# A change to a kernel

A Trainium2 kernel in Tile for eight cores. Each change is traced through the code before it is run; then its result is given, and at the end why.

## The inputs

From the reference program:

~~~python
kernel_name = 'mk_adaln_ffn_d1_seqx_r4_936328'
_drawn_inputs = setup_float32
def setup_float32(seed: int=0):
    np.random.seed(seed)
    _w = jnp.asarray
    def _rec_inputs():
        import jax
        import jax.numpy as jnp
        _rk = jax.random.key(0)
        x = -1.394e-06 + 0.9999 * jax.random.normal(jax.random.fold_in(_rk, 1), (16, 256, 512), jnp.float32)
        _lenS = 256 - jax.random.randint(jax.random.fold_in(_rk, 7), (16,), 0, max(1, 256 // 4) + 1, jnp.int32)
        _lenS2 = 256 - jax.random.randint(jax.random.fold_in(_rk, 8), (16,), 0, max(1, 256 // 4) + 1, jnp.int32)
        cond_2048 = -0.00499425 + 1.0058 * jax.random.normal(jax.random.fold_in(_rk, 11), (16, 512), jnp.float32)
        return (x, cond_2048)
    x, cond_2048 = _rec_inputs()
    def _L0_cond_setup():
        import jax, jax.numpy as jnp
        import numpy as np
        B, T, D = (16, 128, 512)
        key = jax.random.key(0)
        k0, k1, k2, k3 = jax.random.split(key, 4)
        scale = 1.0 / np.sqrt(D)
        return {'initial_state': jax.random.normal(k0, (B, D), jnp.float32), 'inputs': jax.random.normal(k1, (B, T, D), jnp.float32), 'W_ih': jax.random.normal(k2, (D, 3 * D), jnp.float32) * scale, 'W_hh': jax.random.normal(k3, (D, 3 * D), jnp.float32) * scale, 'b_ih': jnp.zeros((3 * D,), jnp.float32), 'b_hh': jnp.zeros((3 * D,), jnp.float32)}
    _L0_cond_all = _L0_cond_setup()
    _L0_cond_in = {k: v for k, v in _L0_cond_all.items() if k in ('W_ih', 'W_hh', 'b_ih', 'b_hh')}
    del _L0_cond_all
    def _L0_ffn_setup():
        import jax, jax.numpy as jnp
        import numpy as np
        TOP_K = 2
        key = jax.random.key(0)
        ks = jax.random.split(key, 5)
        B, T, D, E, H = (4, 512, 512, 8, 352)
        s = 1.0 / np.sqrt(D)
        sh = 1.0 / np.sqrt(H)
        return {'x': jax.random.normal(ks[0], (B, T, D), dtype=jnp.float32), 'Wg': jax.random.normal(ks[1], (E, D), dtype=jnp.float32) * s, 'W1': jax.random.normal(ks[2], (E, H, D), dtype=jnp.float32) * s, 'W2': jax.random.normal(ks[3], (E, H, D), dtype=jnp.float32) * s, 'W3': jax.random.normal(ks[4], (E, D, H), dtype=jnp.float32) * sh}
    _L0_ffn_all = _L0_ffn_setup()
    _L0_ffn_in = {k: v for k, v in _L0_ffn_all.items() if k in ('Wg', 'W1', 'W2', 'W3')}
    del _L0_ffn_all
    return {'x': x, 'cond_2048': cond_2048, 'L0_cond_W_ih': _L0_cond_in['W_ih'], 'L0_cond_W_hh': _L0_cond_in['W_hh'], 'L0_cond_b_ih': _L0_cond_in['b_ih'], 'L0_cond_b_hh': _L0_cond_in['b_hh'], 'L0_ffn_Wg': _L0_ffn_in['Wg'], 'L0_ffn_W1': _L0_ffn_in['W1'], 'L0_ffn_W2': _L0_ffn_in['W2'], 'L0_ffn_W3': _L0_ffn_in['W3']}
def setup_float32(seed=0):
    import zlib
    import numpy as np
    out = dict(_drawn_inputs(seed))
    spreads = {'L0_cond_b_ih': (0.0, 0.1), 'L0_cond_b_hh': (0.0, 0.323)}
    factors = {'cond_2048': 3.616}
    for name, (base, spread) in spreads.items():
        noise = np.random.default_rng([zlib.crc32(name.encode()), seed]).standard_normal(out[name].shape)
        drawn = base * np.exp(spread * noise) if base else spread * noise
        out[name] = jnp.asarray(drawn.astype(out[name].dtype))
    for name, factor in factors.items():
        out[name] = (out[name] * factor).astype(out[name].dtype)
    return out
def setup_inputs():
    return {k: jnp.asarray(v).astype(jnp.bfloat16) for k, v in setup_float32(0).items()}
~~~

## The kernel

This version passes the check below. Parts that the changes do not touch are left out, as marked.

~~~python
import concourse.bass as bass
import concourse.tile as tile
from concourse import mybir
from concourse.libnrt import PhysicalAddress, get_dma_mask_from_physical, logical_to_physical_core_id
from concourse.masks import make_identity
ACT = mybir.ActivationFunctionType
OP = mybir.AluOpType
F32 = mybir.dt.float32
BF = mybir.dt.bfloat16
L = 8
C = 32
NB = 2
NC = NB * C
PASSES = 3
M = L // 2
RING = 8
EA = 5
CAP = 256
# ... lines 19 to 22 left out
def kernel(tc: tile.TileContext, ins: dict, outs: list) -> None:
# ... lines 24 to 30 left out
    with tc.sbuf_pool(name="const", bufs=1) as cp, tc.sbuf_pool(name="work", bufs=2) as wp:
# ... lines 32 to 74 left out
        for lo in range(2):
            late(nc.sync.dma_start(out=xres[lo * 64:(lo + 1) * 64, :, :], in_=xv[:, lo:L:2, :]))
        ident = cp.tile([128, 128], BF, name="ident")
        make_identity(nc, ident[:])
        ones = cp.tile([128, 1], BF, name="ones")
        nc.vector.memset(ones[:], 1.0)
        iota8 = cp.tile([128, 8], F32, name="iota8")
        nc.gpsimd.iota(iota8[:], pattern=[[1, 8]], base=0, channel_multiplier=0,
                       allow_small_or_imprecise_dtypes=True)
        iota8e = cp.tile([128, 8], F32, name="iota8e")
        nc.gpsimd.iota(iota8e[:], pattern=[[CAP, 8]], base=0, channel_multiplier=0,
                       allow_small_or_imprecise_dtypes=True)
# ... lines 87 to 94 stand in the diff
                       allow_small_or_imprecise_dtypes=True)
        allone = cp.tile([128, 128], BF, name="allone")
        nc.gpsimd.memset(allone[:], 1.0)
        before = cp.tile([128, 128], BF, name="before")
        nc.gpsimd.affine_select(out=before[:], in_=allone[:], compare_op=OP.is_gt, fill=0.0, base=0,
                                pattern=[[1, 128]], channel_multiplier=-1)
        pcol = cp.tile([128, 8], F32, name="pcol")
        nc.gpsimd.memset(pcol[:], 1.0)
        nc.gpsimd.affine_select(out=pcol[:], in_=pcol[:], compare_op=OP.is_ge, fill=0.0, base=0,
                                pattern=[[-16, 8]], channel_multiplier=1)
        nc.gpsimd.affine_select(out=pcol[:], in_=pcol[:], compare_op=OP.is_ge, fill=0.0, base=15,
                                pattern=[[16, 8]], channel_multiplier=-1)
        mod16 = cp.tile([128, 8, 16], F32, name="mod16")
        prow = cp.tile([128, 8, 16], F32, name="prow")
        nc.gpsimd.iota(mod16[:], pattern=[[0, 8], [1, 16]], base=0, channel_multiplier=0,
                       allow_small_or_imprecise_dtypes=True)
        pmod = cp.tile([128, 1], F32, name="pmod")
        nc.gpsimd.iota(pmod[:], pattern=[[0, 1]], base=0, channel_multiplier=1,
                       allow_small_or_imprecise_dtypes=True)
        pdiv = cp.tile([128, 8], F32, name="pdiv")
        psum16 = cp.tile([128, 1], F32, name="psum16")
        nc.vector.tensor_tensor(out=pdiv[:], in0=pcol[:], in1=iota8[:], op=OP.mult)
# ... lines 117 to 122 stand in the diff
        hgr = [cp.tile([128, CAP + 1, 4], BF, name=f"hg{i}") for i in range(RING)]
        gidx = [cp.tile([128, 129], mybir.dt.uint16, name=f"gidx{i}") for i in range(2)]
        for t in gidx:
            nc.gpsimd.memset(t[:, 128:129], 0)
        pr = cp.tile([128, 2, 4], F32, name="pr")
        cidx = [cp.tile([128, 2, 2, 8], mybir.dt.uint16, name=f"cidx{i}") for i in range(3)]
        cnt = cp.tile([1, 16], mybir.dt.int32, name="cnt")
# ... lines 130 to 136 stand in the diff
        for t in yv:
            nc.gpsimd.memset(t[:], 0.0)
        negid = cp.tile([128, 128], BF, name="negid")
        nc.vector.tensor_scalar(out=negid[:], in0=ident[:], scalar1=-1.0, scalar2=None, op0=OP.mult)
        fin = cp.tile([128, 4, NB, C], BF, name="fin")
        hsx = [cp.tile([128, 4, NB, 34], BF, name=f"hsx{i}") for i in range(2)]
        for i in range(2):
            nc.vector.memset(hsx[i][:], 0.0)
        ha = cp.tile([128, 2, L, NC], BF, name="ha")
        hb = cp.tile([128, 2, L, NC], BF, name="hb")
        hh = [ha, hb]
# ... lines 148 to 151 left out
        with tc.psum_pool(name="ps0", bufs=1) as ps0, tc.psum_pool(name="ps1", bufs=4) as ps1:
# ... lines 153 to 156 left out
            for kt in range(4):
                nc.vector.tensor_copy(out=bhn[:, kt, :], in_=stp[:, 28 + kt:29 + kt].to_broadcast([128, NC]))
            nc.vector.tensor_copy(out=wgt[:], in_=stp[:, 32:64].rearrange("p (e k) -> p k e", k=4))
            for i in range(2):
                nc.vector.tensor_copy(out=hsx[i][:, :, :, 1], in_=stp[:, 0:8].rearrange("p (b k) -> p k b", k=4))
# ... lines 162 to 171 left out
        def hs(k):
            return hh[k // 2][:, k % 2].rearrange("p l n -> p (l n)")
        pxg = tc.psum_pool(name="psx", bufs=1)
        px = pxg.__enter__()
        sm = px.tile([128, 512], F32, name="sm")
        lists = px.tile([128, 512], F32, name="lists")
        bank = [px.tile([128, 512], F32, name=f"bank{i}") for i in range(6)]
        for t in bank[0:3]:
            nc.vector.memset(t[:, CAP:2 * CAP], 0.0)
        gate = {(g, X): bank[i][:, 0:2 * NC].rearrange("p (m n) -> p m n", m=2)
                for i, (g, X) in enumerate((g, X) for g in "rnz" for X in range(2))}
        def score(j):
            cols = slice((j + 2) % 4 * 128, (j + 2) % 4 * 128 + 128)
# ... lines 185 to 194 stand in the diff
                dst = hs4[:, j * 128:(j + 1) * 128, 2 * X:2 * X + 2].rearrange("p n k -> p k n")
                if engs[X] is nc.scalar:
                    nc.scalar.copy(out=dst, in_=src)
                else:
                    engs[X].tensor_copy(out=dst, in_=src)
        rt = {}
        def route1(hf, ve):
# ... lines 202 to 214 stand in the diff
            rp = sm[:, 32 + hf * 16:48 + hf * 16].rearrange("p (j e) -> p j e", e=8)
            nc.tensor.matmul(rp, lhsT=before[:], rhs=oo[:], start=True, stop=False, skip_group_check=True)
            nc.tensor.matmul(rp[:, 1, :], lhsT=allone[:], rhs=oo[:, 0, :], start=False, stop=True, skip_group_check=True)
# ... lines 218 to 257 stand in the diff
            for w, (h, e0, e1) in enumerate(parts):
                if h != hf:
                    continue
                yo = wp.tile([128, 4], F32, name="yo")
                ve.tensor_scalar(out=yo[:], in0=sof, scalar1=1.0 - CAP * e0, scalar2=None, op0=OP.add)
                if e1 - e0 < 8:
                    inside = wp.tile([128, 4], F32, name="inside")
# ... lines 265 to 284 stand in the diff
                                    data=hs4[:, hf * 256:hf * 256 + 256, :].rearrange("p n k -> p (n k)").bitcast(F32).rearrange("p (n k) -> p n k", k=2),
                                    idxs=gidx[hf][:, e * 16:e * 16 + 17], i_know_this_is_slow=True)
        why = "a count of at most CAP tokens, at least one after the max with 1"
        pn = [nc.tensor.shape_register(i) for i in range(16)]
        pg = [nc.tensor.shape_register(16 + i) for i in range(16)]
        an = [nc.scalar.shape_register(i) for i in range(16)]
        a2 = [nc.scalar.shape_register(16 + i) for i in range(8)]
        ay = [nc.scalar.shape_register(24 + i) for i in range(8)]
        cv = {}
        def counts(hf):
            _, v = nc.values_load_multi_w_load_instructions(
                cnt[0:1, hf * 8:hf * 8 + 8], engines=[mybir.EngineType.PE, mybir.EngineType.Activation], min_val=1, max_val=CAP,
                skip_runtime_bounds_check_because=why)
            nc.tensor.move_shape(pn[hf * 8:hf * 8 + 4], [[(1, c)] for c in v[0:4]])
            nc.tensor.move_shape(pg[hf * 8:hf * 8 + 4], [[(4, c)] for c in v[0:4]])
            nc.tensor.move_shape(pn[hf * 8 + 4:hf * 8 + 8], [[(1, c)] for c in v[4:8]])
            nc.tensor.move_shape(pg[hf * 8 + 4:hf * 8 + 8], [[(4, c)] for c in v[4:8]])
            for q in range(0, 8, 4):
                nc.scalar.move_shape(an[hf * 8 + q:hf * 8 + q + 4], [[(1, c)] for c in v[q:q + 4]])
            cv[hf] = v
        def counts2(hf):
            v = cv[hf]
            for q in range(0, 8, 4):
                nc.scalar.move_shape(a2[q:q + 4], [[(1, c), (CAP, 2)] for c in v[q:q + 4]])
                nc.scalar.move_shape(ay[q:q + 4], [[(4, c), (1, 2)] for c in v[q:q + 4]])
        if True:
            def one_step(prev, cur, l):
                with tc.manual_schedule(engines={mybir.EngineType.PE, mybir.EngineType.Activation, mybir.EngineType.DVE}):
                    step(prev, cur, l)
            def step(prev, cur, l):
                def hk(k):
                    if l == 0:
                        return prev[:, k, :, 1:33]
                    return hh[k // 2][:, k % 2, l - 1, :]
                def hold(X):
                    if l == 0:
                        return prev[:, 2 * X:2 * X + 2, :, 1:33]
                    return hh[X][:, :, l - 1, :].rearrange("p k (b c) -> p k b c", b=NB)
                def hnew(X):
                    if cur is fin:
                        return fin[:, 2 * X:2 * X + 2, :, :]
                    if l < L - 1:
                        return hh[X][:, :, l, :].rearrange("p k (b c) -> p k b c", b=NB)
                    return cur[:, 2 * X:2 * X + 2, :, 2:34]
                cell(hk, hold, hnew, lambda m: gi[:, m:m + 2, l, :])
            def cell(hk, hold, hnew, gin):
                ps = gate
                def inject(gname, X):
                    m0 = {"r": 0, "z": 4, "n": 8}[gname]
                    src = bhn[:, 2 * X:2 * X + 2, :] if gname == "n" else gin(m0 + 2 * X)
                    nc.tensor.matmul(ps[gname, X], lhsT=ident[:], rhs=src, start=True, stop=False, skip_group_check=True)
                def mm(gname, X, ks):
                    m0 = {"r": 0, "z": 4, "n": 8}[gname] + 2 * X
                    for mi in range(2):
                        for k in ks:
                            nc.tensor.matmul(ps[gname, X][:, mi, :],
                                             lhsT=whh_s[:, k, (m0 + mi) * 128:(m0 + mi + 1) * 128],
                                             rhs=hk(k), start=False, stop=False, skip_group_check=True)
# ... lines 343 to 362 left out
                for X in range(2):
                    for nm in ("r", "z", "zc", "u", "n", "v", "w"):
                        T[nm, X] = wp.tile([128, 2, NC], BF, name=f"{nm}{X}")
# ... lines 366 to 369 left out
                def f4(a):
                    return a.rearrange("p k (b c) -> p k b c", b=NB)
                def umul(X):
                    nc.vector.tensor_tensor(out=T["u", X][:], in0=ps["n", X], in1=T["r", X][:], op=OP.mult)
                def uadd(X):
                    nc.vector.tensor_tensor(out=T["u", X][:], in0=T["u", X][:], in1=gin(8 + 2 * X), op=OP.add)
                def vmul(X):
                    nc.vector.tensor_tensor(out=f4(T["v", X][:]), in0=f4(T["z", X][:]), in1=hold(X), op=OP.mult)
                def wmul(X):
                    nc.vector.tensor_tensor(out=T["w", X][:], in0=T["zc", X][:], in1=T["n", X][:], op=OP.mult)
# ... lines 380 to 399 left out
            def ends():
                for X in range(2):
                    nc.gpsimd.tensor_copy(out=hh[X][:, :, L - 1, :].rearrange("p k (b c) -> p k b c", b=NB),
                                          in_=hsx[0][:, 2 * X:2 * X + 2, :, 2:34])
            def differ(e0, e1, n):
                d = wp.tile([128, 4, NB, C], BF, name="d")
                d2 = wp.tile([128, 4, NB, C], BF, name="d2")
                q2 = wp.tile([128, 4, NB, C], BF, name="q2")
                chk = sm[0:1, 256:256 + n * NB].rearrange("p (b c) -> p b c", b=NB)
                for X in range(2):
                    ks = slice(2 * X, 2 * X + 2)
                    nc.vector.tensor_tensor(out=d[:, ks, :, 0:n], in0=e1(X), in1=e0(X), op=OP.subtract)
                    nc.vector.tensor_tensor(out=d2[:, ks, :, 0:n], in0=d[:, ks, :, 0:n], in1=d[:, ks, :, 0:n], op=OP.mult)
                    for k in range(2):
                        nc.scalar.activation(out=q2[:, 2 * X + k, :, 0:n], in_=e1(X)[:, k], func=ACT.Square, scale=TOL ** 0.5)
# ... lines 415 to 423 stand in the diff
            for p in range(PASSES):
                for l in range(L):
                    one_step(hsx[(p + 1) % 2], hsx[p % 2], l)
            spread(0, (nc.gpsimd, nc.gpsimd))
            ends()
# ... lines 429 to 452 stand in the diff
                with tc.For_i(0, 2, 1) as rnd:
                    more = nc.values_load(ci[:], min_val=0, max_val=1)
                    with tc.For_i(0, more * (1 + rnd * (C - PASSES - 2)), 1):
                        nc.vector.tensor_copy(out=st, in_=hsx[0][:, :, :, 1:33])
                        with tc.For_i(0, L, 1) as l:
                            cell(lambda k: st[:, k], lambda X: st[:, 2 * X:2 * X + 2], lambda X: st[:, 2 * X:2 * X + 2],
                                 lambda m: gi[:, m:m + 2, bass.ds(l, 1), :].rearrange("p m l n -> p m (l n)"))
# ... lines 460 to 483 stand in the diff
        evp = evg.__enter__()
        wq = tc.sbuf_pool(name="moew", bufs=3, reuse_waits="tile")
        mp = wq.__enter__()
        every = [evp.tile([128, 8, 512], BF, name=f"every{j}") for j in range(4)]
        if True:
            ccg = tc.collective(replica_groups=[list(range(8))], shared_outs=[t[:] for t in every], sems=4)
            cc = ccg.__enter__()
            ov = out[:, :, :].rearrange("(r b) (c l) d -> (b c) r l d", r=8, l=L)
            def send(js):
                for arm in tc.SwitchCoreId([mybir.EngineType.Pool, mybir.EngineType.SP], n=256):
                    rank = arm.logical % 8
                    first = arm.logical - rank
                    phys = [logical_to_physical_core_id(first + r, arm.pa.node_id) for r in range(8)]
                    for j in js:
                        if rank:
                            to = PhysicalAddress.from_phys(phys[0])
                            cc.remote_dma(every[j][:, rank, :], every[j][:, 0, :], remote_sem=cc.sems[j], local_sem=None,
                                          pid=to.pnc, routing_id=to.rid,
                                          dma_engine_mask=get_dma_mask_from_physical(arm.pa.phys, phys[0]))
                        else:
                            if j == 0:
                                cc.wait_entry_barrier(synchronizes=[every[0][:]])
                            got = sum(bin(get_dma_mask_from_physical(p, phys[0])).count("1") for p in phys[1:])
                            cc.wait_inc(cc.sems[j], got, acquire=[every[j][:]])
                            for lo in range(2):
                                nc.sync.dma_start(out=ov[:, :, (2 * j + M) % L + lo, :], in_=every[j][lo * 64:(lo + 1) * 64, :, :])
            hg, gs = {}, {}
            abt = [t[:].rearrange("p (w n) -> p w n", w=2) for t in bank[0:3]]
            gyt = [t[:].rearrange("p (w n) -> p w n", w=2) for t in bank[3:6]]
            turnc = [0]
            def gy():
                turnc[0] += 1
                return gyt[turnc[0] % 3]
# ... lines 517 to 523 stand in the diff
                    ab = abt[t]
                    for w, wt in enumerate((w1t, w2t)):
                        for k in range(4):
                            nc.tensor.matmul(ab[:, w, :].shape_from_register(pn[i]),
                                             lhsT=wt[:, k, e * 352 + h0:e * 352 + h0 + 128],
                                             rhs=hgr[i % RING][:, 0:CAP, k].shape_from_register(pg[i]),
                                             start=(k == 0), stop=(k == 3), skip_group_check=True)
# ... lines 531 to 537 stand in the diff
                    y = gy()
                    for mi in range(2):
                        m = 2 * m2 + mi
                        for t, h0 in enumerate((0, 128, 256)):
                            nc.tensor.matmul(y[:, mi, :].shape_from_register(pn[i]),
                                             lhsT=w3t[:, e * 3 + t, m * 128:(m + 1) * 128],
                                             rhs=gs[i][:, t, :].shape_from_register(pn[i]),
                                             start=(t == 0), stop=(t == 2), skip_group_check=True)
                    nc.scalar.activation(
                        out=place(hf, e)[:, :, 2 * m2:2 * m2 + 2].rearrange("p s k -> p k s").shape_from_register(ay[e]),
                        in_=y.shape_from_register(a2[e]), func=ACT.Copy)
            gts = {}
            def pick(w):
                gts[w] = mp.tile([128, 2, 2, 128, 4], BF, name="gt")
                nc.gpsimd.indirect_copy(out=gts[w][:].rearrange("p a c n k -> p (a c n) k").bitcast(F32),
                                        data=yv[w][:].bitcast(F32), idxs=cidx[w][:].rearrange("p j c s -> p (j c s)"),
                                        i_know_this_is_slow=True)
            def merge(j, w, a, b, dif, first=True):
                if first and dif:
                    nc.tensor.matmul(b[:], lhsT=ident[:], rhs=xres[:, (j + 2) % 4, :], start=True, stop=False, skip_group_check=True)
                for k in range(4):
                    blk = slice(k * 128, (k + 1) * 128)
                    y0, y1 = (gts[w][:, j % 2, c, :, k] for c in range(2))
                    if dif:
                        nc.tensor.matmul(a[:, blk], lhsT=y0, rhs=negid[:], start=first and k == 0, stop=False, skip_group_check=True)
                        nc.tensor.matmul(b[:, blk], lhsT=y0, rhs=ident[:], start=False, stop=False, skip_group_check=True)
                        nc.tensor.matmul(a[:, blk], lhsT=y1, rhs=ident[:], start=False, stop=False, skip_group_check=True)
                    else:
                        nc.tensor.matmul(a[:, blk], lhsT=y0, rhs=ident[:], start=first and k == 0, stop=False, skip_group_check=True)
                        nc.tensor.matmul(b[:, blk], lhsT=y1, rhs=ident[:], start=first and k == 0, stop=False, skip_group_check=True)
            def finish(j, a, b, how):
                o = every[j][:, 0, :]
                t0 = mp.tile([128, 512], BF, name="t0")
                t1 = mp.tile([128, 512], BF, name="t1")
                p0, p1 = pr[:, 0, j:j + 1], pr[:, 1, j:j + 1]
                if how == "sep":
                    nc.scalar.activation(out=t1[:], in_=b[:], func=ACT.Copy, scale=p1)
                    nc.vector.scalar_tensor_tensor(out=t0[:], in0=a[:], scalar=p0, in1=xres[:, (j + 2) % 4, :], op0=OP.mult, op1=OP.add)
                    nc.vector.tensor_tensor(out=o, in0=t0[:], in1=t1[:], op=OP.add)
                    return
                nc.scalar.copy(out=t0[:], in_=b[:])
                if how == "act":
                    nc.scalar.activation(out=t1[:], in_=a[:], func=ACT.Copy, scale=p1)
# ... lines 581 to 624 stand in the diff
                merge(3, 2, bank[0], bank[1], True, False)
                finish(2, lists, sm, "sep")
                finish(3, bank[0], bank[1], "dif")
            send((2, 3))
            ccg.__exit__(None, None, None)
        pxg.__exit__(None, None, None)
        wq.__exit__(None, None, None)
        evg.__exit__(None, None, None)
~~~

## The check

Each version is built for the chip and then run in the instruction-level simulator with its race detector on. The run must end, and the outputs must be finite and agree with the reference within bounds. A version can fail by a data race, a semaphore race, a deadlock, NaN or inf, wrong values, a read of memory that it has not written, or a refusal by the build. The simulator fills memory that was never written with NaN and refuses most reads of bytes that still belong to an earlier tile. Tile gives a tile its slot at its first write; tiles of one tag take their slots in the order in which the code first writes them, while other ready work may be reordered; a deadlock over slots is found when the kernel is built.

## Change 1, to the kernel above

~~~diff
--- before.py
+++ after.py
@@ -87,8 +87,8 @@
         iotac = cp.tile([128, 128], BF, name="iotac")
         nc.gpsimd.iota(iotac[:], pattern=[[1, 128]], base=0, channel_multiplier=0,
                        allow_small_or_imprecise_dtypes=True)
-        iota16 = cp.tile([128, 128], BF, name="iota16")
-        nc.gpsimd.iota(iota16[:], pattern=[[0, 8], [1, 16]], base=0, channel_multiplier=0,
+        iota16 = cp.tile([128, 16], F32, name="iota16")
+        nc.gpsimd.iota(iota16[:], pattern=[[1, 16]], base=0, channel_multiplier=0,
                        allow_small_or_imprecise_dtypes=True)
         tok2 = cp.tile([128, 2], F32, name="tok2")
         nc.gpsimd.iota(tok2[:], pattern=[[256, 2]], base=0, channel_multiplier=2,
@@ -117,6 +117,8 @@
         nc.vector.tensor_reduce(out=psum16[:], in_=pdiv[:], axis=mybir.AxisListType.X, op=OP.add)
         nc.vector.scalar_tensor_tensor(out=pmod[:], in0=psum16[:], scalar=-16.0, in1=pmod[:], op0=OP.mult, op1=OP.add)
         nc.vector.tensor_scalar(out=prow[:], in0=mod16[:], scalar1=pmod[:], scalar2=None, op0=OP.is_equal)
+        rep16 = cp.tile([16, 128], BF, name="rep16")
+        nc.vector.tensor_copy(out=rep16[:], in_=prow[0:16].rearrange("p a b -> p (a b)"))
         neg1 = cp.tile([128, 1], BF, name="neg1")
         nc.vector.memset(neg1[:], -1.0)
         hs4 = cp.tile([128, 512, 4], BF, name="hs4")
@@ -130,7 +132,8 @@
         mx = cp.tile([128, 4, 8], F32, name="mx")
         ix = cp.tile([128, 4, 8], mybir.dt.uint32, name="ix")
         s_all = [cp.tile([128, CAP], BF, name=f"s{i}") for i in range(3)]
-        for t in s_all:
+        b_all = [cp.tile([128, CAP], BF, name=f"b{i}") for i in range(3)]
+        for t in s_all + b_all:
             nc.gpsimd.memset(t[:], 0.0)
         parts = [(0, 0, 8), (1, 0, EA), (1, EA, 8)]
         yv = [cp.tile([128, 1 + CAP * (e1 - e0), 4], BF, name=f"yv{i}") for i, (_, e0, e1) in enumerate(parts)]
@@ -185,10 +188,14 @@
             sc = sm[:, j * 8:(j + 1) * 8]
             for k in range(4):
                 nc.tensor.matmul(sc, lhsT=hs(k)[:, cols], rhs=wgt[:, k, :], start=(k == 0), stop=(k == 3), skip_group_check=True)
+            yield
             scs = wp.tile([128, 8], F32, name="scs")
             nc.vector.tensor_copy(out=scs[:], in_=sc)
+            yield
             nc.vector.max(out=mx[:, j, :], in_=scs[:])
+            yield
             nc.vector.max_index(out=ix[:, j, :], in_max=mx[:, j, :], in_values=scs[:])
+            yield
         def spread(j, engs):
             for X in range(2):
                 src = hh[X][:, :, (2 * j + M) % L:(2 * j + M) % L + 2, :].rearrange("p k l n -> p k (l n)")
@@ -202,13 +209,16 @@
             js = slice(2 * hf, 2 * hf + 2)
             ixf = wp.tile([128, 2, 2], F32, name="ixf")
             ve.tensor_copy(out=ixf[:], in_=ix[:, js, 0:2].rearrange("p j c -> p c j"))
+            yield
             oc = wp.tile([128, 2, 2, 8], F32, name="oc")
             nc.vector.tensor_tensor(out=oc[:].rearrange("p c j e -> p (c j) e"),
                              in0=ixf[:].rearrange("p c j -> p (c j)").unsqueeze(2).to_broadcast([128, 4, 8]),
                              in1=iota8[:].unsqueeze(1).to_broadcast([128, 4, 8]), op=OP.is_equal)
+            yield
             oo = wp.tile([128, 2, 8], BF, name="oo")
             ve.tensor_tensor(out=oo[:], in0=oc[:, 0], in1=oc[:, 1], op=OP.add)
             rt[hf] = oc, oo
+            yield
         def route2(hf, ve):
             js = slice(2 * hf, 2 * hf + 2)
             oc, oo = rt[hf]
@@ -218,40 +228,62 @@
             tot = sm[0:1, 64 + hf * 8:72 + hf * 8]
             for q in range(2):
                 nc.tensor.matmul(tot, lhsT=ones[:], rhs=oo[:, q, :], start=(q == 0), stop=(q == 1), skip_group_check=True)
+            yield
             at = wp.tile([128, 2, 8], F32, name="at")
             nc.vector.tensor_tensor(out=at[:], in0=rp, in1=iota8e[:].unsqueeze(1).to_broadcast([128, 2, 8]), op=OP.add)
+            yield
             sl = wp.tile([128, 2, 2, 8], F32, name="sl")
             nc.vector.tensor_tensor(out=sl[:].rearrange("p c j e -> p c (j e)"), in0=oc[:].rearrange("p c j e -> p c (j e)"),
                              in1=at[:].rearrange("p j e -> p (j e)").unsqueeze(1).to_broadcast([128, 2, 16]), op=OP.mult)
+            yield
             so = wp.tile([128, 2, 2], F32, name="so")
             nc.vector.tensor_reduce(out=so[:].rearrange("p j c -> p c j"), in_=sl[:], axis=mybir.AxisListType.X, op=OP.add)
             sof = so[:].rearrange("p j c -> p (j c)")
+            yield
             hi0 = wp.tile([128, 4], F32, name="hi0")
             hi = wp.tile([128, 4], F32, name="hi")
             lo = wp.tile([128, 4], F32, name="lo")
             nc.vector.tensor_scalar(out=hi0[:], in0=sof, scalar1=1.0 / 16, scalar2=-15.0 / 32, op0=OP.mult, op1=OP.add)
+            yield
             nc.vector.tensor_scalar(out=hi0[:], in0=hi0[:], scalar1=1.5 * 2.0 ** 23, scalar2=None, op0=OP.add)
+            yield
             nc.vector.tensor_scalar(out=hi[:], in0=hi0[:], scalar1=-1.5 * 2.0 ** 23, scalar2=None, op0=OP.add)
+            yield
             nc.vector.scalar_tensor_tensor(out=lo[:], in0=hi[:], scalar=-16.0, in1=sof, op0=OP.mult, op1=OP.add)
             rt[hf] = hi, lo, so, sof, tot
+            yield
         def route2b(hf, ve):
             hi, lo, so, sof, tot = rt[hf]
-            lh = wp.tile([128, 4, 128], BF, name="lh")
+            lh0 = wp.tile([128, 4, 16], F32, name="lh0")
+            nc.vector.tensor_tensor(out=lh0[:], in0=lo[:].unsqueeze(2).to_broadcast([128, 4, 16]),
+                                    in1=iota16[:].unsqueeze(1).to_broadcast([128, 4, 16]), op=OP.is_equal)
+            yield
+            lh = wp.tile([128, 4, 16], BF, name="lh")
+            nc.vector.tensor_tensor(out=lh[:].rearrange("p (j c) s -> p j (c s)", c=2),
+                                    in0=lh0[:].rearrange("p (j c) s -> p j (c s)", c=2),
+                                    in1=tok2[:].unsqueeze(2).to_broadcast([128, 2, 32]), op=OP.mult)
             hh_ = wp.tile([128, 4, 128], BF, name="hh_")
             for q in range(4):
-                nc.vector.tensor_scalar(out=lh[:, q, :], in0=iota16[:], scalar1=lo[:, q:q + 1], scalar2=None, op0=OP.is_equal)
-                nc.vector.tensor_scalar(out=hh_[:, q, :], in0=iotac[:], scalar1=hi[:, q:q + 1], scalar2=tok2[:, q // 2:q // 2 + 1],
-                                 op0=OP.is_equal, op1=OP.mult)
+                yield
+                nc.vector.tensor_scalar(out=hh_[:, q, :], in0=iotac[:], scalar1=hi[:, q:q + 1], scalar2=None, op0=OP.is_equal)
+            yield
             nc.vector.tensor_scalar(out=cnt[:, hf * 8:hf * 8 + 8], in0=tot, scalar1=1.0, scalar2=None, op0=OP.max)
             rt[hf] = hi, lo, so, sof, lh, hh_
+            yield
         def route3(hf, ve):
             js = slice(2 * hf, 2 * hf + 2)
             hi, lo, so, sof, lh, hh_ = rt[hf]
+            g16 = lists[0:16, 256 + hf * 128:384 + hf * 128]
+            for q in range(4):
+                nc.tensor.matmul(g16, lhsT=lh[:, q, :], rhs=hh_[:, q, :], start=(q == 0), stop=(q == 3), skip_group_check=True)
+            gb = wp.tile([16, 128], BF, name="gb")
+            nc.scalar.copy(out=gb[:], in_=g16)
+            yield
             gl = lists[:, hf * 128:hf * 128 + 128]
-            for q in range(4):
-                nc.tensor.matmul(gl, lhsT=lh[:, q, :], rhs=hh_[:, q, :],
-                                 start=(q == 0), stop=(q == 3), skip_group_check=True)
+            nc.tensor.matmul(gl, lhsT=rep16[:], rhs=gb[:], start=True, stop=True, skip_group_check=True)
+            yield
             nc.vector.tensor_copy(out=gidx[hf][:, 0:128], in_=gl)
+            yield
         def route4(hf, ve):
             js = slice(2 * hf, 2 * hf + 2)
             hi, lo, so, sof, lh, hh_ = rt[hf]
@@ -265,20 +297,30 @@
                     nc.vector.tensor_scalar(out=inside[:], in0=sof, scalar1=CAP * (e0 or e1) - 0.5, scalar2=None,
                                             op0=OP.is_gt if e0 else OP.is_lt)
                     ve.tensor_tensor(out=yo[:], in0=yo[:], in1=inside[:], op=OP.mult)
+                yield
                 sb = wp.tile([128, 4, 8], F32, name="sb")
                 nc.vector.scalar_tensor_tensor(out=sb[:], in0=yo[:].unsqueeze(2).to_broadcast([128, 4, 8]),
                                                scalar=2.0, in1=pcol[:].unsqueeze(1).to_broadcast([128, 4, 8]),
                                                op0=OP.mult, op1=OP.mult)
+                yield
                 lst = sm[:, 80 + w * 32:112 + w * 32]
                 nc.tensor.matmul(lst, lhsT=prow[:].rearrange("p a b -> p (a b)"), rhs=sb[:].rearrange("p a b -> p (a b)"),
                                  start=True, stop=True, skip_group_check=True)
+                yield
                 nc.vector.tensor_copy(out=cidx[w][:].rearrange("p j c s -> p (j c s)"), in_=lst)
+            yield
             dm = wp.tile([128, 2], F32, name="dm")
             ve.tensor_tensor(out=dm[:], in0=mx[:, js, 1], in1=mx[:, js, 0], op=OP.subtract)
+            yield
             th = wp.tile([128, 2], F32, name="th")
             nc.scalar.activation(out=th[:], in_=dm[:], func=ACT.Tanh, scale=0.5)
+            yield
             for c in range(2):
                 ve.tensor_scalar(out=pr[:, c, js], in0=th[:], scalar1=c - 0.5, scalar2=0.5, op0=OP.mult, op1=OP.add)
+        def run(parts_):
+            for part in parts_:
+                for _ in part:
+                    pass
         def gather(i):
             hf, e = divmod(i, 8)
             nc.gpsimd.indirect_copy(out=hgr[i % RING][:].rearrange("p n k -> p (n k)").bitcast(F32).rearrange("p (n k) -> p n k", k=2),
@@ -415,9 +457,11 @@
                 for k in range(4):
                     nc.tensor.matmul(chk, lhsT=ones[:], rhs=d2[:, k, :, 0:n], start=(k == 0), stop=False, skip_group_check=True)
                     nc.tensor.matmul(chk, lhsT=neg1[:], rhs=q2[:, k, :, 0:n], start=False, stop=(k == 3), skip_group_check=True)
-                cm = wp.tile([1, 1], F32, name="cm")
-                nc.vector.tensor_reduce(out=cm[:], in_=chk, axis=mybir.AxisListType.XY, op=OP.max)
-                nc.vector.tensor_scalar(out=ci[:], in0=cm[:], scalar1=0.0, scalar2=None, op0=OP.is_gt)
+                def verdict():
+                    cm = wp.tile([1, 1], F32, name="cm")
+                    nc.vector.tensor_reduce(out=cm[:], in_=chk, axis=mybir.AxisListType.XY, op=OP.max)
+                    nc.vector.tensor_scalar(out=ci[:], in0=cm[:], scalar1=0.0, scalar2=None, op0=OP.is_gt)
+                return verdict
             warm = cp.tile([128, 1], F32, name="warm")
             nc.vector.memset(warm[:], 0.0)
             ci = cp.tile([1, 1], mybir.dt.int32, name="ci")
@@ -429,24 +473,27 @@
             spread(1, (nc.gpsimd, nc.gpsimd))
             for l in range(M):
                 if l == 0:
-                    score(0)
+                    run([score(0)])
                 if l == 1:
-                    score(1)
-                    route1(0, nc.gpsimd)
+                    run([score(1), route1(0, nc.gpsimd)])
                 if l == 2:
-                    route2(0, nc.vector)
+                    run([route2(0, nc.vector)])
                 if l == 3:
-                    route2b(0, nc.vector)
-                    score(2)
+                    run([route2b(0, nc.vector), score(2)])
                     spread(2, (nc.gpsimd, nc.gpsimd))
                 one_step(hsx[0], fin if l == M - 1 else None, l)
-            differ(lambda X: hh[X][:, :, M - 1, :].rearrange("p k (b c) -> p k b c", b=NB), lambda X: fin[:, 2 * X:2 * X + 2], C)
-            route3(0, nc.vector)
+            late3 = differ(lambda X: hh[X][:, :, M - 1, :].rearrange("p k (b c) -> p k b c", b=NB), lambda X: fin[:, 2 * X:2 * X + 2], C)
+            for X in range(2):
+                nc.vector.tensor_copy(out=hh[X][:, :, M - 1, :].rearrange("p k (b c) -> p k b c", b=NB), in_=fin[:, 2 * X:2 * X + 2])
+            late3()
+            run([route3(0, nc.vector)])
             for i in range(4):
                 gather(i)
-            route4(0, nc.gpsimd)
             counts(0)
             counts2(0)
+            run([score(3)])
+            spread(3, (nc.vector, nc.vector))
+            run([route1(1, nc.vector), route4(0, nc.vector)])
             flag = nc.values_load(ci[:], min_val=0, max_val=1)
             with tc.If(flag > 0, preferred_fallthrough_block=False):
                 st = hsx[1][:, :, :, 0:32]
@@ -460,24 +507,19 @@
                             for X in range(2):
                                 nc.vector.tensor_copy(out=hh[X][:, :, bass.ds(l, 1), :].rearrange("p k l (b c) -> p k (l b) c", b=NB),
                                                       in_=st[:, 2 * X:2 * X + 2])
-                        differ(lambda X: hsx[0][:, 2 * X:2 * X + 2, :, 2:33], lambda X: st[:, 2 * X:2 * X + 2, :, 0:31], C - 1)
+                        differ(lambda X: hsx[0][:, 2 * X:2 * X + 2, :, 2:33], lambda X: st[:, 2 * X:2 * X + 2, :, 0:31], C - 1)()
                         nc.vector.tensor_copy(out=hsx[0][:, :, :, 2:34], in_=st)
-                for X in range(2):
-                    nc.vector.tensor_copy(out=fin[:, 2 * X:2 * X + 2],
-                                          in_=hh[X][:, :, M - 1, :].rearrange("p k (b c) -> p k b c", b=NB))
-                for j in range(3):
-                    score(j)
+                for j in range(4):
+                    run([score(j)])
                     spread(j, (nc.gpsimd, nc.gpsimd))
-                for part in (route1, route2, route2b, route3, route4):
-                    part(0, nc.vector)
+                run([part(0, nc.vector) for part in (route1, route2, route2b, route3, route4)])
+                run([route1(1, nc.vector)])
                 for i in range(4):
                     gather(i)
                 counts(0)
                 counts2(0)
             with tc.high_priority():
                 nc.scalar.activation(out=warm[:], in_=warm[:], func=ACT.Silu)
-        for X in range(2):
-            nc.vector.tensor_copy(out=hh[X][:, :, M - 1, :].rearrange("p k (b c) -> p k b c", b=NB), in_=fin[:, 2 * X:2 * X + 2])
         w3sg.__exit__(None, None, None)
         w3g.__exit__(None, None, None)
         evg = tc.sbuf_pool(name="moe", bufs=1, reuse_waits="tile")
@@ -517,7 +559,7 @@
             def place(hf, e):
                 w, e0 = [(w, e0) for w, (h, e0, e1) in enumerate(parts) if h == hf and e0 <= e < e1][0]
                 return yv[w][:, 1 + (e - e0) * CAP:1 + (e - e0 + 1) * CAP]
-            def up(i):
+            def up(i, viasb=()):
                 hf, e = divmod(i, 8)
                 gs[i] = mp.tile([128, 3, CAP], BF, name="gs")
                 for t, h0 in enumerate((0, 128, 256)):
@@ -531,7 +573,14 @@
                     st = s_all[t]
                     nc.scalar.activation(out=st[:, :].shape_from_register(an[i]),
                                          in_=ab[:, 0, :].shape_from_register(an[i]), func=ACT.Silu)
-                    nc.vector.tensor_tensor(out=gs[i][:, t, :], in0=ab[:, 1, :], in1=st[:, :], op=OP.mult)
+                    if t in viasb:
+                        sb_ = b_all[t]
+                        nc.scalar.activation(out=sb_[:, :].shape_from_register(an[i]),
+                                             in_=ab[:, 1, :].shape_from_register(an[i]), func=ACT.Copy)
+                        nc.vector.tensor_tensor(out=gs[i][:, t, :], in0=sb_[:, :], in1=st[:, :], op=OP.mult)
+                    else:
+                        nc.vector.tensor_tensor(out=gs[i][:, t, :], in0=ab[:, 1, :], in1=st[:, :], op=OP.mult)
+                    between(i, t)
             def down(i):
                 hf, e = divmod(i, 8)
                 for m2 in range(2):
@@ -581,44 +630,47 @@
                     nc.vector.tensor_tensor(out=o, in0=t0[:], in1=t1[:], op=OP.add)
                 else:
                     nc.vector.scalar_tensor_tensor(out=o, in0=a[:], scalar=p1, in1=t0[:], op0=OP.mult, op1=OP.add)
+            todo = iter(())
+            def chain(*gens):
+                for g in gens:
+                    yield from g
+            def pop(n):
+                for _ in range(n):
+                    next(todo, None)
+            def between(i, t):
+                pop(pops.get(i, 0))
+            pops = {0: 1, 1: 2, 2: 3, 3: 2, 4: 2, 5: 3, 6: 3, 7: 3}
+            todo = chain(route2(1, nc.vector), route2b(1, nc.vector), route3(1, nc.vector), route4(1, nc.vector))
             for i in range(4, 8):
                 gather(i)
-            for i in range(17):
-                if i < 16:
-                    up(i)
-                if i >= 1:
-                    down(i - 1)
-                if i == 0:
-                    score(3)
-                    spread(3, (nc.vector, nc.vector))
-                    route1(1, nc.vector)
-                if i == 1:
-                    route2(1, nc.vector)
-                if i == 2:
-                    route2b(1, nc.vector)
-                if i == 3:
-                    route3(1, nc.vector)
-                    for q in range(8, 12):
-                        gather(q)
-                if 3 < i < 8:
-                    gather(i + 8)
-                if i == 5:
-                    route4(1, nc.vector)
-                if i == 6:
-                    counts(1)
-                if i == 8:
-                    counts2(1)
-                if i == 9:
-                    pick(0)
-                if i in (12, 13):
-                    merge(i - 12, 0, lists, sm, True)
-                    finish(i - 12, lists, sm, "act")
-                if i == 13:
-                    pick(1)
-                    send((0, 1))
-                if i == 16:
-                    merge(2, 1, lists, sm, False)
-                    merge(3, 1, bank[0], bank[1], True)
+            with tc.manual_schedule(engines={mybir.EngineType.PE, mybir.EngineType.Activation, mybir.EngineType.DVE}):
+                for i in range(17):
+                    if i < 16:
+                        up(i, (0, 1, 2) if i < 5 else (2,))
+                    if i >= 1:
+                        down(i - 1)
+                    if i == 5:
+                        for q in range(8, 13):
+                            gather(q)
+                    if 5 < i < 9:
+                        gather(i + 7)
+                    if i == 6:
+                        counts(1)
+                    if i == 8:
+                        for _ in todo:
+                            pass
+                        counts2(1)
+                    if i == 9:
+                        pick(0)
+                    if i in (12, 13):
+                        merge(i - 12, 0, lists, sm, True)
+                        finish(i - 12, lists, sm, "act")
+                    if i == 13:
+                        pick(1)
+                    if i == 16:
+                        merge(2, 1, lists, sm, False)
+                        merge(3, 1, bank[0], bank[1], True)
+            send((0, 1))
             pick(2)
             with tc.manual_schedule(engines={mybir.EngineType.PE, mybir.EngineType.Activation, mybir.EngineType.DVE}):
                 merge(2, 2, lists, sm, False, False)
~~~

### Trace

1. The diff, hunk by hunk:
 - `iota16` becomes [128,16] F32.
 - `rep16` [16,128] BF is added from `prow`; `b_all` (three tiles) is added and memset.
 - `score` and `route1` to `route4` become generators; `run` drains them.
 - `route2b` builds `lh` as [128,4,16] scaled by `tok2`. `route3` goes through `lists[0:16, 256:512]`, `gb` and `rep16`.
 - `differ` returns `verdict`.
 - The copy `fin` to `hh` moves before the `If`. `score(3)`, `spread(3)` and `route1(1)` move before it too, and are repeated inside it.
 - `up` gains `viasb` and a call of `between`. The expert loop goes under `manual_schedule`, the second half's routing is popped from `todo`, and `send((0, 1))` moves after the loop.

2. Is the new index list right? Row k of `rep16` is `prow[k]`, which is 1 where `mod16` equals `pmod` = k, so `rep16[k, m]` is 1 for m % 16 = k. `g16[s, h]` sums `lh * hh_` over tokens, one token per used slot. `gl[m, h] = g16[m % 16, h]`, which is what the replicated `iota16` gave. The scale uses `tok2[:, j]` over `(c s)` with q = 2j + c, matching the old `q // 2`. Values are even and at most 256 + 254 = 510, exact in BF in both `lh` and `gb`. The list values are unchanged.

3. PSUM columns of `lists`: `gl` takes 0:256 and `g16` takes 256:512, both in one 2 KiB bank. The Trainium skill's PSUM page says a starting matmul clears bits and not data. The four `g16` matmuls finish before ACT reads them, and `gl` is one matmul depending on `gb`, so no half-open group loses its bits. ACT reads and DVE reads of the tile are ordered by Tile's bank tracking.

4. `b_all`: `sb_` is written for `an[i]` columns and read for all 256. `for t in s_all + b_all` memsets it, so the tail is zero or a finite older value. ACT reads `ab[:, 1, :]` from PSUM, which is legal. When t is not in `viasb`, DVE still reads all of `ab[:, 1, :]`, covered by the memset of columns CAP to 2*CAP of banks 0 to 2.

5. Are `gidx[1]`, `cnt` and `cidx` written before their readers? Yields: `route2` 8, `route2b` 7, `route3` 3, together 18. `route4(1)` has two parts of 3, then 3 more, so 9. Pops per trip are three times `pops[i]`: i=0 gives 3, i=1 gives 9 in total, i=2 gives 18. The copy into `gidx[1]` is issued with the 18th pop, in `up(2)`; the gathers of 8 to 12 come at i=5. The copy into `cnt` is issued by pop 15, and `counts(1)` comes at i=6. `route4` ends by pop 28, during i=4, so the `for _ in todo` at i=8 finds nothing left. The readers come late enough.

6. The gather ring: at i=5 gathers 8 to 12 overwrite `hgr[0]` to `hgr[4]`, whose readers `up(0)` to `up(4)` stand earlier. At i=6, 7, 8 gathers 13, 14, 15 overwrite slots 5, 6, 7 after `up(5)`, `up(6)`, `up(7)`. `up(13)` follows gather 13 by seven trips. `counts2(1)` at i=8 rewrites `a2` and `ay` after `down(7)`, and `down(8)` is at i=9. No overtaken slot here.

7. `hh` at M - 1: `differ` reads the old value as `e0`, then the DVE copy from `fin` overwrites it, then `score(3)` reads l = 2, 3 (columns 128:256). In the taken branch, the inner loop rewrites every `hh[..., l]` and all four scores run again, so dropping the copy back to `fin` loses nothing: its only later reader was the removed copy.

8. `send((0, 1))` after the loop: `every[0]` and `every[1]` are finished at i=12 and 13, so the later send only delays. `pick(1)` at i=13 follows `down(12)`, the last expert of part 1.

9. What does `route1(1)` leave for `route2(1)`? It ends with `rt[hf] = oc, oo`, where both are `wp.tile` objects made in that call. The code calls it twice: before the `If`, `run([route1(1, nc.vector), route4(0, nc.vector)])`, and inside it, `run([route1(1, nc.vector)])`. Python traces the branch body whatever the flag will be, so after tracing `rt[1]` names the inner pair.

10. Then `todo = chain(route2(1, nc.vector), ...)` stands outside the `If`. Its first lines take `oc, oo = rt[hf]` and issue `lhsT=before[:], rhs=oo[:]`, `allone` with `oo[:, 0, :]`, the `ones` totals, and the product with `oc`. These read the tiles whose only writer stands under `tc.If(flag > 0, ...)`.

11. Is there a line that carries the outer pair over? Formerly the branch ran the five parts only for hf = 0, leaving results in `gidx`, `cidx`, `cnt` and `pr`, all from `cp`; `route1(1)` ran once, unconditionally. `score(3)`'s results `mx`, `ix` are `cp` tiles and survive both paths. `oc` and `oo` have no such home.

12. Could the slots coincide? Tag `oc` has two slots and four first writes in code order: `route1(0)`, `route1(1)`, then the inner two. In turn these would take 0, 1, 0, 1, so the inner pair may lie on the bytes of the outer `route1(1)`, with equal values. Even then, with the flag 0, the bytes were last written as the outer tile, and the inner tile never had its first write. The read in `up(0)`'s first pop is of bytes that still belong to an earlier tile, which the simulator refuses. Were the slots different, the bytes would be those of `route1(0)`.

13. Is the branch skipped? `TOL` is in left-out lines, so the flag cannot be computed. The `If` is the repair for recurrences that have not converged after three passes; `preferred_fallthrough_block=False` and the work placed ahead point to it being skipped normally. If taken, the inner tiles are written and the fault is hidden.

14. Weighing: index arithmetic, pops, ring and banks close on printed lines. The one open fault is the conditional pair in `rt[1]`, met at the first matmul of `route2(1)` whenever the flag is 0. The forecast is a refused read of a tile not written on the path executed. The doubt is whether coinciding slots with equal data slip through.

Verdict before the run: it reads memory that it has not written, or goes out of bounds (chance of passing: 36 in 100).

### Result

The version read memory that it had not written, or went out of bounds.

~~~text
concourse.bass_interp.WorkerFailure: Worker process crashed during simulation: 1 (exit code 1), 2 (exit code 1), 3 (exit code 1), 4 (exit code 1), 5 (exit code 1), 6 (exit code 1), 7 (exit code 1), 8 (exit code 1)
Worker 1 raised RuntimeError: Attempt to read data for sbuf tensor oo_3351 (id: 535) accessed memory that's potentially conflicting with
- oo_3033 (line 218, id: 489)
(The other workers' errors are in this exception's `raised`, and on stderr.)
~~~

## Trying a fix

Steps 9 to 12 found it: `oo_3351` (id 535) is the branch's `oo` from `route1(1)`, never written when the branch is skipped; `oo_3033` (id 489) earlier owns the bytes. Its partner `oc` has the same slip. The branch must refill the outer pair, already kept in `rt[1]`.

~~~diff
--- before.py
+++ after.py
@@ -211,10 +211,11 @@
             ve.tensor_copy(out=ixf[:], in_=ix[:, js, 0:2].rearrange("p j c -> p c j"))
             yield
-            oc = wp.tile([128, 2, 2, 8], F32, name="oc")
+            again = hf == 1 and hf in rt
+            oc = rt[hf][0] if again else wp.tile([128, 2, 2, 8], F32, name="oc")
             nc.vector.tensor_tensor(out=oc[:].rearrange("p c j e -> p (c j) e"),
                              in0=ixf[:].rearrange("p c j -> p (c j)").unsqueeze(2).to_broadcast([128, 4, 8]),
                              in1=iota8[:].unsqueeze(1).to_broadcast([128, 4, 8]), op=OP.is_equal)
             yield
-            oo = wp.tile([128, 2, 8], BF, name="oo")
+            oo = rt[hf][1] if again else wp.tile([128, 2, 8], BF, name="oo")
             ve.tensor_tensor(out=oo[:], in0=oc[:, 0], in1=oc[:, 1], op=OP.add)
             rt[hf] = oc, oo
~~~

`rt[1]` names one pair on both paths: written before the `If` and rewritten inside it. The pair now holds one of two slots across the branch, while the inner `route1(0)` takes the other, free after the outer `route2(0)`, so no deadlock over slots should follow. No space is added. `cv[0]` is not read after the branch. What weighs against a pass is a second fault in the reordered expert loop that the early stop hid. Chance of passing: 82 in 100.

The patched version passed the check.

The pass confirms that one pair serving both paths removes the refused read. It does not show which path ran, and the patched version was not run on a chip. The patch cures the fault and keeps every part of the change; the outer pair holds a slot of each tag across the `If`. Calling `route1(1, ...)` once after the `If` would also mend it, but gives up placing it ahead.

## Why change 1 failed

The deciding rule, from the stated check and the message, is that most reads of bytes still belonging to an earlier tile are refused, this one among them. Before the change `route1(1, ...)` ran once, outside the `If`, so the pair was written on either path.

A chip is unclear: if the bytes belonged to the outer `route1(1)`, they hold the wanted values; if to `route1(0)`, the other half's routing would be used.

The trace in hindsight. Steps 9, 10 and 12 decided it. The counts of step 5 hold: 8, 7, 3 and 9 yields, with 3, 9, 18, 24 and 30 pops after trips 0 to 4, and the pass of the patched version agrees. Step 13 rested on the left-out `TOL` and a guess that the branch is skipped; the refused read supports it. Step 14's doubt, whether coinciding slots with equal data would slip through, is answered by the stated check, which goes by the tile that owns the bytes and not by their value. Which outer call owned the slot stays open. The patched version showed no second fault.

To carry over. When code inside a runtime `If` rebinds a Python name, or an entry of a dictionary, to a fresh pool tile, check which tile a reader after the `If` names once the branch has been traced, and whether that tile is written when the branch is skipped.
